# A change to a kernel

A Trainium2 kernel in raw Bass. Each change is traced through the code before it is run; then its result is given, and at the end why.

## The inputs

From the reference program:

~~~python
kernel_name = 'mk_recurrent_d1_jaxref_r4_0fa64e'
~~~

The reference program's inputs, by name, type and shape:

~~~text
L0_attn_x: float32 [8, 512, 256]
L0_attn_Wq: float32 [256, 256]
L0_attn_Wk: float32 [256, 256]
L0_attn_Wv: float32 [256, 256]
L0_attn_Wo: float32 [256, 256]
L0_attn_Wf: float32 [16, 256]
L0_attn_delta: float32 [16]
L0_attn_norm_weight: float32 [256]
L0_ffn_gate_w: float32 [8, 256]
L0_ffn_w_gate: float32 [8, 1024, 256]
L0_ffn_w_up: float32 [8, 1024, 256]
L0_ffn_w_down: float32 [8, 256, 1024]
~~~

## The kernel

This version passes the check below. Parts that the changes do not touch are left out, as marked.

~~~python
from contextlib import ExitStack
import numpy as np
import concourse.bass as bass
from concourse import mybir
ALU = mybir.AluOpType
ACT = mybir.ActivationFunctionType
AX = mybir.AxisListType
F32 = mybir.dt.float32
F32R = mybir.dt.float32r
I32 = mybir.dt.int32
U32 = mybir.dt.uint32
P = 128
B, N, D = 8, 512, 256
H, HD = 16, 16
E, I = 8, 1024
CAP = N // E * 2
TPB = N // P
NT = B * TPB
KD = D // P
NL = E + H
NLP = 32
HH = H // KD
# ... lines 23 to 26 left out
MI = I // P
# ... lines 28 to 31 left out
TOPK_ROUND = 8
def f32(ap):
    return ap.bitcast(F32)
def spread(ap, n):
    return ap.unsqueeze(len(ap.shape)).broadcast_to([*ap.shape, n])
def build(nc, x, w_attn, w_logit, delta, norm_w, w_experts, out):
    xn_dram = nc.dram_tensor("xn_dram", [B * N, D], F32, kind="Internal").ap()
    xt_dram = nc.dram_tensor("xt_dram", [B, P, KD * N], F32, kind="Internal").ap()
    qk_dram = nc.dram_tensor("qk_dram", [2, 2, 2, D, N], F32, kind="Internal").ap()
    lb_tiles = nc.dram_tensor("lb_tiles", [NT, H, P], F32, kind="Internal").ap()
    s_dram = nc.dram_tensor("s_dram", [B, P, TPB * D], F32, kind="Internal").ap()
    ffn_dram = nc.dram_tensor("ffn_dram", [B * N, D], F32, kind="Internal").ap()
    x_tiles = x.rearrange("(t p) d -> p t d", p=P)
    xn_tiles = xn_dram.rearrange("(t p) d -> p t d", p=P)
    with ExitStack() as whole:
        def sb_in(stack):
            return lambda name, shape, dt=F32: stack.enter_context(nc.sbuf_tensor(name, shape, dt))
        def ps_in(stack):
            return lambda name, shape: stack.enter_context(nc.psum_tensor(name, shape, F32))
        def sems_in(stack):
            def make(*names):
                made = [stack.enter_context(nc.semaphore(n)) for n in names]
                return made if len(made) > 1 else made[0]
            return make
        def pair_in(stack):
            make = sems_in(stack)
            return lambda name: [make(f"{name}0"), make(f"{name}1")]
        makers = (sb_in, ps_in, sems_in, pair_in)
        sb = sb_in(whole)
        d_out = sems_in(whole)("d_out")
# ... lines 62 to 70 stand in the diff
        exp_tot = sb("exp_tot", [P, KD, NT])
        block_mask = sb("block_mask", [P, G4, 2, HD])
        one_col = sb("one_col", [P, 1])
        v_pad = sb("v_pad", [P, TPB, HH, 3, HD])
        arena = sb("arena", [P, NT * D], F32R)
        fixed = (q_stacks(arena), v_pad, block_mask, one_col)
        qs1, xg, small = sb("qs1", [P, KD, N]), sb("xg", [P, TPB, D]), sb("small", [P, TPB * D])
        logits = qs1[:, :, :].rearrange("p k n -> p (k n)")[:, 0:NT * NL].rearrange("p (t n) -> p t n", n=NL)
        turned = (xg[:, :, :].rearrange("p t d -> p (t d)"), small)
        tri, ones = sb("tri", [P, P]), sb("ones", [P, P])
        head_rows = sb("head_rows", [H, KD, P])
        delta_row = sb("delta_row", [P, H])
        xt_stored = pair_in(whole)("xt_stored")
        normalise(nc, stage_of(makers), x_tiles, xn_tiles, xt_dram, w_attn, w_logit, delta, norm_w, ident, tri, ones,
                  head_rows, delta_row, logits, turned, xt_stored, attn_w, wo_r, arena, fixed)
        mixed(nc, stage_of(makers), x, out, xn_dram, xt_dram, qk_dram, lb_tiles, s_dram, ffn_dram, w_experts, d_out,
              ident, tri, ones, head_rows, delta_row, logits, qs1, xg, small, xt_stored, aff_t, top_val, top_at,
              neg_lb, exp_rest, exp_tot, attn_w, wo_r, topk, arena, fixed)
# ... lines 89 to 96 left out
def normalise(nc, stage, x_tiles, xn_tiles, xt_dram, w_attn, w_logit, delta, norm_w, ident, tri, ones, head_rows,
              delta_row, logits, turned, xt_stored, attn_w, wo_r, arena, fixed):
    stack, sb, ps, sem, pair = stage
    SHARED = range(3, B)
    SLOTS = 4
    KEPT = 2
    with stack:
# ... lines 104 to 117 left out
        t_ps = [ps(f"t_ps{s}", [P, KD, N]) for s in range(2)]
        l_ps = [ps(f"l_ps{s}", [P, 512]) for s in range(2)]
        lt_ps = [ps(f"lt_ps{s}", [P, 512]) for s in range(2)]
        x_in = [sem(f"x_in{b}") for b in range(B)]
        w_in, consts, setup = sem("w_in"), sem("consts"), sem("setup")
        w_hi, w_lo, wo_scaled = sem("w_hi"), sem("w_lo"), sem("wo_scaled")
        st, aggr, var_done, root, nw = sem("st"), sem("aggr"), sem("var_done"), sem("root"), sem("nw")
        xn_done = [sem(f"xn_done{b}") for b in range(B)]
        xn_stored = [sem(f"xn_stored{s}") for s in range(SLOTS)]
        t_done, t_read, kept_hi, kept_lo = pair("t_done"), pair("t_read"), sem("kept_hi"), sem("kept_lo")
# ... lines 128 to 130 left out
        with nc.Block() as block:
# ... lines 132 to 148 left out
            def _(pool):
                pool.memset(ident[:, :], 0.0).then_inc(consts, 1)
# ... lines 151 to 154 left out
                pool.affine_select(out=ident[:, :], in_=ident[:, :], compare_op=ALU.not_equal, fill=1.0,
# ... lines 156 to 176 left out
                def finish_root(g):
                    r = slice(g * 2 * TPB, (g + 1) * 2 * TPB)
                    pool.wait_ge(root, g + 1)
                    for k in range(2):
# ... lines 181 to 183 left out
                        pool.tensor_tensor(newton[:, r], rstd[:, r], rstd[:, r], ALU.mult).then_inc(nw, 1)
                        pool.wait_ge(nw, at + 1)
                        pool.tensor_tensor(newton[:, r], newton[:, r], var[:, r], ALU.mult).then_inc(nw, 1)
                        pool.wait_ge(nw, at + 2)
                        pool.tensor_scalar(newton[:, r], newton[:, r], -0.5, 1.5, ALU.mult, ALU.add).then_inc(nw, 1)
                        pool.wait_ge(nw, at + 3)
                        pool.tensor_tensor(rstd[:, r], rstd[:, r], newton[:, r], ALU.mult).then_inc(nw, 1)
                    pool.wait_ge(nw, 10 * g + 8)
                    pool.tensor_tensor(shift[:, r], rstd[:, r], mv[:, r, 0], ALU.mult).then_inc(nw, 1)
                    pool.wait_ge(nw, 10 * g + 9)
                    pool.tensor_scalar(shift[:, r], shift[:, r], -1.0, None, ALU.mult).then_inc(nw, 1)
# ... lines 195 to 200 left out
                for b in range(KEPT):
                    pool.wait_ge(kept_hi, b + 1)
                    pool.tensor_tensor(xt_at[b][:, LO, :, :], turned[b][:, :].rearrange("p (k n) -> p k n", k=KD),
                                       f32(xt_at[b][:, HI, :, :]), ALU.subtract).then_inc(kept_lo, 1)
                pool.wait_ge(w_hi, 2)
                for n in (1, 0, 2):
                    pool.tensor_tensor(attn_w[:, LO, n, :, :], w_raw[:, n, :, :], f32(attn_w[:, HI, n, :, :]),
                                       ALU.subtract).then_inc(w_lo, 1)
                pool.tensor_tensor(wo_r[:, LO, :, :], w_raw[:, 3, :, :], f32(wo_r[:, HI, :, :]),
                                   ALU.subtract).then_inc(w_lo, 1)
            @block.scalar
            def _(act):
# ... lines 213 to 216 left out
                def roots(g):
                    r = slice(g * 2 * TPB, (g + 1) * 2 * TPB)
                    act.wait_ge(var_done, g + 1)
                    act.activation(rstd[:, r], var[:, r], ACT.Abs_reciprocal_sqrt).then_inc(root, 1)
                def scaled(b):
# ... lines 222 to 226 left out
                    for t in range(TPB // parts(b)):
                        tile = b * TPB + t
                        ins = act.activation(xn[s][:, t, :], x_all[:, tile, :], ACT.Identity,
                                             scale=rstd[:, tile:tile + 1], bias=shift[:, tile:tile + 1])
                    ins.then_inc(xn_done[b], 1)
# ... lines 232 to 267 left out
            def _(dve):
# ... lines 269 to 272 left out
                def variances(g):
# ... lines 274 to 278 left out
                    dve.tensor_scalar(var[:, first:last], mv[:, first:last, 1], LN_EPS, None, ALU.add)\
                       .then_inc(var_done, 1)
                def scaled(b):
# ... lines 282 to 286 left out
                    for t in range(TPB // 2, TPB):
                        tile = b * TPB + t
                        ins = dve.tensor_scalar(xn[s][:, t, :], x_all[:, tile, :], mv[:, tile, 0:1],
                                                rstd[:, tile:tile + 1], ALU.subtract, ALU.mult)
                    ins.then_inc(xn_done[b], 1)
# ... lines 292 to 303 left out
                for g in range(3):
# ... lines 305 to 307 left out
                    if g == 1:
                        dve.wait_ge(w_in, 64)
                        for k in range(KD):
                            dve.tensor_scalar(w_raw[:, 3, k, :], w_raw[:, 3, k, :], norm_col[:, k:k + 1], None,
                                              ALU.mult).then_inc(wo_scaled, 1)
# ... lines 313 to 330 left out
            def _(pe):
                pe.wait_ge(consts, 8)
                def turn(b):
# ... lines 334 to 339 left out
                    for k in range(KD):
                        for t in range(TPB):
                            mm = pe.transpose(t_ps[s][:, k, t * P:(t + 1) * P], xn[b % SLOTS][:, t, k * P:(k + 1) * P],
                                              ident[:, :])
                    mm.then_inc(t_done[s], 1)
                def project(b):
# ... lines 346 to 349 left out
                    for k in range(KD):
                        for t in range(TPB):
                            at = slice(k * N + t * P, k * N + (t + 1) * P)
                            mm = pe.matmul(l_ps[s][t * NLP:(t + 1) * NLP, 0:P], wl[:, k, :], turned[s][:, at],
                                           start=(k == 0), stop=(k == KD - 1), skip_group_check=True)
                    mm.then_inc(l_done[s], 1)
                def turn_back(b):
# ... lines 357 to 360 left out
                    pe.transpose(lt_ps[s][:, 0:P], l_sb[s][:, :], ident[:, :]).then_inc(lt_done[s], 1)
# ... lines 362 to 369 left out
def top_step(dve, topk, n, aff_t, top_val, top_at):
    r, step = n // 3, n % 3
    at = slice(r * TOPK_ROUND, (r + 1) * TOPK_ROUND)
    if n:
        dve.wait_ge(topk, n)
    if step == 0:
        dve.max(top_val[:, at], aff_t[:, :]).then_inc(topk, 1)
    elif step == 1:
        dve.max_index(top_at[:, at], top_val[:, at], aff_t[:, :]).then_inc(topk, 1)
    else:
        dve.match_replace(aff_t[:, :], top_val[:, at], aff_t[:, :], -1.0).then_inc(topk, 1)
def mixed(nc, stage, x, out, xn_dram, xt_dram, qk_dram, lb_tiles, s_dram, ffn_dram, w_experts, d_out, ident, tri, ones,
          head_rows, delta_row, logits, qs1, xg, small, xt_stored, aff_t, top_val, top_at, neg_lb, exp_rest, exp_tot,
          attn_w, wo_r, topk, arena, fixed):
    stack, sb, ps, sem, pair = stage
# ... lines 385 to 389 left out
    HALVES = B // TPB
    STEPS = HALVES * MI
    AHEAD = 8
    TS, XS = B * SB, E * STEPS
    LAST = AHEAD + XS + 1
    GATE, UP, DOWN = 0, KD * P, 2 * KD * P
    ROUNDS = CAP // TOPK_ROUND
# ... lines 397 to 399 left out
    FIRST = [("k", 0, 0), ("k", 0, 1), ("q", 0, 0), ("q", 0, 1), ("v", 0, 0)]
# ... lines 401 to 405 left out
    SPECIAL = {("gate", 3): ("top", 0, 0), ("gate", 5): ("x", 0, 0)}
# ... lines 407 to 415 left out
    order = {job: n for n, job in enumerate(FIRST)}
    for u in range(LAST):
        for where in ("gate", "down"):
            if job_of(where, u):
                order[job_of(where, u)] = len(order)
    IQ = {("k", 0): 0, ("k", 1): 1, ("q", 0): 2, ("q", 1): 3}
    def piece(first, words):
        return f32(arena[:, first:first + words])
    def by_tile(ap):
        return ap.rearrange("p (t h) -> p t h", h=H)
    with stack:
        xt = x_pieces(arena)
        s_at = [piece(1024 * b, 1024) for b in range(B)]
        k_st = [sb(f"k_st{s}", [3 * PAIR, NPAIR, P], F32R) for s in range(2)]
# ... lines 430 to 436 stand in the diff
        dec_both = sb("dec_both", [P, 2, G4, P])
        dec = [dec_both[:, s, :, :] for s in range(2)]
        state, sq = (small[:, n * D:(n + 1) * D].rearrange("p (k n) -> p k n", k=KD) for n in range(2))
        s_sb = [small[:, n * D:(n + 1) * D] for n in range(2, 4)]
        e_row = sb("e_row", [P, KD, N])
        ot = sb("ot", [P, 2, KD, P], F32R)
        peak = sb("peak", [P, NT])
        tot_t = sb("tot_t", [H, NT])
        ms = sb("ms", [P, NT])
        ln_ms = sb("ln_ms", [P, NT])
        r0 = sb("r0", [P, NT])
        r1 = sb("r1", [P, NT])
        r2 = sb("r2", [P, NT])
        w_raw = [sb(f"w_raw{s}", [P, BW]) for s in range(2)]
        w_r = sb("w_r", [P, MI, 2, BW], F32R)
        xgt = sb("xgt", [P, 2, KD, B * CAP], F32R)
        sg = sb("sg", [P, 512])
        hid_r = [sb(f"hid_r{s}", [P, 2, 512], F32R) for s in range(2)]
        y_sb = sb("y_sb", [P, TPB, D])
        gate_all = sb("gate_all", [P, E, B])
        idx_all = sb("idx_all", [P, E, B], I32)
        batch_base = sb("batch_base", [P, B, E])
        f_at = [f32(w_r[:, b, :, :]).rearrange("p l n -> p (l n)")[:, 0:TPB * D] for b in range(B)]
        x_at = [t[:, :, :].rearrange("p a b -> p (a b)") for t in (qs[0], qs[1], lb_row[0], lb_row[1], k_f, xg)] \
# ... lines 461 to 467 stand in the diff
        lf, tot = c1, en
        lb = by_tile(sg[:, :])
        lbt = lb_row[1][:, TPB:2 * TPB, :]
        g_row = [e_row[:, :, :].rearrange("p k n -> p (k n)"), small[:, :]]
        g_ps = ps("g_ps", [P, 512])
        up_ps = [ps(f"up_ps{s}", [P, 512]) for s in range(2)]
        y_ps = ps("y_ps", [P, TPB, D])
        a_ps = ps("a_ps", [P, G4, P])
        o_ps = ps("o_ps", [P, 512])
        m_ps = ps("m_ps", [P, 512])
        o_both = o_ps[:, 0:D].rearrange("p (k n) -> p k n", k=KD)
# ... lines 479 to 485 stand in the diff
        xt_in, row_in, lb_in, masked = pair("xt_in"), sem("row_in"), pair("lb_in"), sem("masked")
        st_in, qk_out, qk_th, qk_hi, lo_done = pair("st_in"), pair("qk_out"), sem("qk_th"), sem("qk_hi"), sem("lo_done")
        e_done, a_done, a_read, av_done = sem("e_done"), sem("a_done"), sem("a_read"), sem("av_done")
        row_exp, qs_done, inter_done = sem("row_exp"), sem("qs_done"), sem("inter_done")
        s_step, s_done, o_sq, o_hi, o_lo = sem("s_step"), sem("s_done"), sem("o_sq"), sem("o_hi"), sem("o_lo")
        s_out = pair("s_out")
        zero_set, zeroed, base_set = sem("zero_set"), sem("zeroed"), sem("base_set")
        w_in, w_hi, w_lo = pair("w_in"), sem("w_hi"), sem("w_lo")
        gathered, x_hi, scattered, y_read = sem("gathered"), sem("x_hi"), sem("scattered"), sem("y_read")
        g_done, sg_done, t_done = sem("g_done"), sem("sg_done"), sem("t_done")
        up_done, h_done, hh_done, hl_done, dn_done = (sem("up_done"), sem("h_done"), sem("hh_done"),
                                                      sem("hl_done"), sem("dn_done"))
        r_step, x_in, s_in = sem("r_step"), sem("x_in"), sem("s_in")
        f_in, g2_done, c_step, o_done, o_out = sem("f_in"), sem("g2_done"), sem("c_step"), sem("o_done"), sem("o_out")
        f_in = [sem(f"f_in{b}") for b in range(B)]
        def block_of(u):
            m = u % SB - 2
            n = u // SB * MI + m
            return n if 0 <= m < MI and n < E * MI else None
        with nc.Block() as block:
            @block.sync
            def _(sp):
                def load_x(b):
# ... lines 509 to 511 left out
                    sp.wait_ge(m_done, order["v", b - 2, 1] + 1)
# ... lines 513 to 539 left out
                def load_stacks(ch):
# ... lines 541 to 546 left out
                    cols = slice(c * P, (c + 1) * P)
# ... lines 548 to 555 left out
                def store_s(ch):
                    sp.wait_ge(m_read, order["y", ch // TPB, ch % TPB] + 1)
                    c = ch % TPB
                    sp.dma_start(s_dram[ch // TPB, :, c * D:(c + 1) * D], s_sb[ch % 2]).then_inc(s_out[ch % 2], 16)
                def fetch_x(b):
                    sp.dma_start(x_at[b].rearrange("p (t d) -> p t d", t=TPB),
                                 x[b * N:(b + 1) * N, :].rearrange("(t p) d -> p t d", p=P)).then_inc(x_in, 16)
# ... lines 563 to 566 left out
                def fetch_f(b):
                    sp.dma_start(f_at[b].rearrange("p (t d) -> p t d", t=TPB),
                                 ffn_dram[b * N:(b + 1) * N, :].rearrange("(t p) d -> p t d", p=P)).then_inc(f_in[b], 16)
                def store_out(b):
                    sp.wait_ge(o_done, b + 1)
                    sp.dma_start(out[b * N:(b + 1) * N, :].rearrange("(t p) d -> p t d", p=P),
# ... lines 573 to 591 left out
                for u in range(LAST):
                    b, at = u // SB, u % SB
                    if u >= 1 and block_of(u - 1) is not None and block_of(u - 1) + 2 < E * MI:
# ... lines 595 to 599 left out
                    if u == TS - SB + 2:
                        sp.wait_ge(m_done, order["v", B - 1, 1] + 1)
# ... lines 602 to 611 left out
                    if u == TS:
# ... lines 613 to 617 left out
                        sp.wait_ge(m_done, order["x", E - 1, 3] + 1)
# ... lines 619 to 623 left out
                    if u == TS + 3:
                        fetch_s(B - 1)
                        sp.wait_ge(scattered, 16 * TPB * (2 * E - 1))
# ... lines 627 to 634 left out
                sp.wait_ge(scattered, 16 * TPB * 2 * E)
# ... lines 636 to 641 left out
            def _(pool):
                def mask(n):
                    pool.wait_ge(lb_in[n % 2], 16 * (n // 2 + 1))
                    pool.affine_select(out=lb_row[n % 2][:, :, :], in_=lb_row[n % 2][:, :, :], compare_op=ALU.is_ge, fill=MASKED,
                                       base=0, pattern=[[0, HH], [1, P]], channel_multiplier=-1).then_inc(masked, 1)
                def low(n):
                    pool.wait_ge(w_hi, n + 1)
                    pool.tensor_tensor(w_r[:, n % MI, LO, :], w_raw[n % 2][:, :], f32(w_r[:, n % MI, HI, :]),
                                       ALU.subtract).then_inc(w_lo, 1)
                def x_low(b):
                    pool.wait_ge(xt_hi, b - 1)
# ... lines 653 to 659 stand in the diff
                    if half == 1:
                        pool.wait_ge(m_done, order["x", e, 1] + 1)
                    elif e >= 1:
                        pool.wait_ge(m_done, order["x", e - 1, 3] + 1)
                    for t in range(TPB):
                        b = half * TPB + t
                        pool.indirect_dma_start(
                            out=xg[:, t, :], out_offset=None, in_=xn_dram[:, :],
                            in_offset=bass.IndirectOffsetOnAxis(ap=idx_all[:, e, b:b + 1], axis=0))\
                            .then_inc(gathered, 16)
                def scatter(n):
                    e, half = n // HALVES, n % HALVES
# ... lines 672 to 674 left out
                    for t in range(TPB):
                        b = half * TPB + t
                        pool.indirect_dma_start(
                            out=ffn_dram[:, :],
                            out_offset=bass.IndirectOffsetOnAxis(ap=idx_all[:, e, b:b + 1], axis=0),
                            in_=y_sb[:, t, :], in_offset=None, compute_op=ALU.add).then_inc(scattered, 16)
                pool.tensor_tensor(z, logits[:, :, E:NL], delta_row[:, :].unsqueeze(1).broadcast_to([P, NT, H]),
                                   ALU.add).then_inc(chain, 1)
                pool.iota(batch_base[:, :, :], pattern=[[N, B], [0, E]], base=0, channel_multiplier=0,
                          allow_small_or_imprecise_dtypes=True).then_inc(base_set, 1)
                def low_part(i):
                    which, m = (k_f, i) if i < 2 else (qs[0], i - 2)
                    pool.wait_ge(qk_hi, i + 1)
                    pool.tensor_tensor(qk_r[i % 2][:, LO, :], which[:, m, :], f32(qk_r[i % 2][:, HI, :]),
                                       ALU.subtract).then_inc(lo_done, 1)
                pool.wait_ge(a_step, 2)
                pool.tensor_scalar(u_sum, en, 1.0, None, ALU.add).then_inc(chain, 1)
                pool.wait_ge(chain, 2)
                pool.tensor_scalar(c1, u_sum, -1.0, None, ALU.add).then_inc(chain, 1)
                pool.wait_ge(chain, 3)
                pool.tensor_tensor(c1, en, c1, ALU.subtract).then_inc(chain, 1)
# ... lines 696 to 698 left out
                pool.tensor_tensor(c1, c1, ru, ALU.mult).then_inc(chain, 1)
                pool.tensor_tensor(z, z, ln_u, ALU.subtract).then_inc(chain, 1)
                pool.wait_ge(chain, 7)
                pool.tensor_tensor(lf, z, c1, ALU.subtract).then_inc(chain, 1)
# ... lines 703 to 705 left out
                pool.tensor_tensor(exp_rest[:, :, :], tot, lb, ALU.subtract).then_inc(chain, 1)
# ... lines 707 to 710 left out
                for u in range(LAST):
# ... lines 712 to 718 left out
                    if u % SB == SB - 1 and u // SB + 1 < E:
                        gather(u // SB + 1, 0)
                    if u % SB == MI and u // SB < E:
# ... lines 722 to 724 left out
                    if block_of(u) is not None:
                        low(block_of(u))
                scatter(2 * E - 1)
                pool.wait_ge(scattered, 16 * TPB * 2 * E)
            @block.scalar
            def _(act):
                def evacuate(job):
                    kind, b, m = job
                    n = order[job]
                    if kind in ("k", "q"):
                        act.wait_ge(m_done, n + 1)
                        act.activation(th[:, :], m_ps[:, :], ACT.Tanh, scale=0.5).then_inc(qk_th, 1)
                    elif kind == "v":
                        act.wait_ge(m_done, n + 1)
                        act.activation(v_pad[:, 2 * m:2 * m + 2, :, 0:3:2, :].rearrange("p c r s d -> p (c r) s d"),
                                       m_ps[:, :].rearrange("p (r s d) -> p r s d", s=2, d=HD), ACT.Copy)\
                           .then_inc(m_read, 1)
                    elif kind == "x":
                        half, kk = m // 2, m % 2
                        act.wait_ge(m_done, n + 1)
                        if b >= 1:
                            act.wait_ge(up_done, (b - 1) * STEPS + (half + 1) * MI)
                        act.activation(xgt[:, HI, kk, half * 512:(half + 1) * 512], m_ps[:, :], ACT.Copy)\
                           .then_inc(x_hi, 1)
                    elif kind == "y":
                        ch = b * TPB + m
                        act.wait_ge(m_done, n + 1)
                        if ch >= 2:
                            act.wait_ge(s_out[ch % 2], 16 * (ch // 2))
                        act.activation(s_sb[ch % 2], m_ps[:, 0:D], ACT.Copy)
                        act.activation(ms[:, ch:ch + 1], m_ps[:, D:D + 1], ACT.Copy).then_inc(m_read, 1)
                def split(job):
                    kind, b, m = job
                    if kind in ("k", "q"):
                        n = 4 * b + IQ[kind, m]
                        whole = k_f if kind == "k" else qs[b % 2]
                        act.wait_ge(m_read, order[job] + 1)
# ... lines 762 to 764 left out
                def decays(t):
# ... lines 766 to 769 left out
                    for j in range(G4):
                        h = g * G4 + j
                        ins = act.activation(dec[p][:, j, :], lb_row[t // 2 % 2][:, h % HH, :], ACT.Exp,
                                             bias=neg_lb[:, ch, h:h + 1])
                    ins.then_inc(e_done, 1)
# ... lines 775 to 777 left out
                def o_halves(ch):
                    act.wait_ge(av_done, NG * (ch + 1))
                    if ch >= 1:
                        act.wait_ge(m_done, order["y", (ch - 1) // TPB, (ch - 1) % TPB] + 1)
# ... lines 782 to 792 left out
                act.wait_ge(soft, 2)
                act.activation(aff, aff, ACT.Exp).then_inc(aff_exp, 1)
# ... lines 795 to 872 left out
            def _(dve):
                def evacuate(job):
                    kind, b, m = job
                    n = order[job]
                    if kind in ("k", "q"):
                        whole = k_f if kind == "k" else qs[b % 2]
                        dve.wait_ge(qk_th, 4 * b + IQ[kind, m] + 1)
                        dve.scalar_tensor_tensor(out=whole[:, m, :], in0=th[:, :], scalar=1.0, in1=m_ps[:, :],
                                                 op0=ALU.add, op1=ALU.mult).then_inc(m_read, 1)
                    elif kind == "kt":
                        dve.wait_ge(m_done, n + 1)
                        if b == 0 and m == 0:
                            dve.wait_ge(a_step, 10)
                        dve.scalar_tensor_tensor(
                            out=kd[:, :].rearrange("p (h d) -> p h d", h=H),
                            in0=m_ps[:, 0:D].rearrange("p (h d) -> p h d", h=H), scalar=0.5,
                            in1=spread(exp_rest[:, b * TPB + m, :], HD), op0=ALU.mult, op1=ALU.mult)\
                           .then_inc(m_read, 1)
                    elif kind == "u":
                        advance(b, m, n)
                    elif kind == "x":
                        half, kk = m // 2, m % 2
                        dst = slice(half * 512, (half + 1) * 512)
                        dve.wait_ge(x_hi, 4 * b + m + 1)
                        dve.tensor_tensor(xgt[:, LO, kk, dst], m_ps[:, :], f32(xgt[:, HI, kk, dst]), ALU.subtract)\
                           .then_inc(m_read, 1)
# ... lines 899 to 909 stand in the diff
                    at = 3 * b + c
                    dve.wait_ge(m_done, n + 1)
                    dve.wait_ge(inter_done, at)
                    if b == 0 and c == 0:
                        for s in range(2):
                            dve.wait_ge(xt_stored[s], 16 * (B // 2 - 1))
                    if c == 0:
                        dve.tensor_tensor(state, new, pairs, ALU.mult).then_inc(m_read, 1)
                        dve.sem_inc(s_done, 1)
                        return
                    dve.wait_ge(s_done, at)
                    for kk in range(KD):
                        ins = dve.scalar_tensor_tensor(
                            out=state[:, kk, :], in0=state[:, kk, :], scalar=exp_tot[:, kk, b * TPB + c:b * TPB + c + 1],
                            in1=new[:, kk, :], op0=ALU.mult, op1=ALU.add)
                    ins.then_inc(m_read, 1)
                    dve.wait_ge(m_read, n + 1)
                    dve.tensor_tensor(state, state, pairs, ALU.mult).then_inc(s_done, 1)
                def split(job):
                    kind, b, m = job
                    if kind in ("k", "q"):
                        n = 4 * b + IQ[kind, m]
                        whole = k_f if kind == "k" else qs[b % 2]
                        if b >= 1:
                            dve.wait_ge(qk_hi, n + 1)
                            dve.tensor_tensor(qk_r[n % 2][:, LO, :], whole[:, m, :], f32(qk_r[n % 2][:, HI, :]),
                                              ALU.subtract).then_inc(lo_done, 1)
                        if IQ[kind, m] == 3:
                            dve.wait_ge(row_exp, b + 1)
                            dve.wait_ge(lo_done, n + 1)
                            dve.scalar_tensor_tensor(out=qs[b % 2][:, :, :], in0=qs[b % 2][:, :, :], scalar=0.5, in1=e_row[:, :, :],
                                                     op0=ALU.mult, op1=ALU.mult).then_inc(qs_done, 1)
                def score(t):
                    p = t % 2
                    dve.wait_ge(a_done, t + 1)
                    dve.wait_ge(e_done, t + 1)
                    dve.scalar_tensor_tensor(out=dec[p], in0=a_ps[:, :, :], scalar=0.25, in1=dec[p],
                                             op0=ALU.mult, op1=ALU.mult).then_inc(a_read, 1)
                def gated(n):
                    e, half = n // HALVES, n % HALVES
# ... lines 950 to 956 stand in the diff
                        ins = dve.tensor_scalar(y_sb[:, t, :], y_ps[:, t, :], gate_all[:, e, b:b + 1], None, ALU.mult)
                        if t % 2 == 1:
                            ins.then_inc(y_read, 1)
                def combine(f):
                    if f == 0:
                        dve.wait_ge(x_in, 16 * B)
                        dve.wait_ge(s_in, 16 * B)
                    dve.wait_ge(g2_done, f + 1)
                    g, scales = g_row[f % 2], r2 if f < F_EARLY else r1
                    if f < F_EARLY:
                        dve.scalar_tensor_tensor(out=g, in0=g, scalar=1.0, in1=f_at[f],
                                                 op0=ALU.add, op1=ALU.mult).then_inc(c_step, 1)
                        dve.wait_ge(c_step, 2 * f + 1)
                    for t in range(TPB):
                        at = slice(t * D, (t + 1) * D)
                        tile = f * TPB + t
                        ins = dve.scalar_tensor_tensor(out=g[:, at], in0=g[:, at], scalar=scales[:, tile:tile + 1],
                                                       in1=s_at[f][:, at], op0=ALU.mult, op1=ALU.mult)
                    ins.then_inc(c_step, 1)
                    dve.wait_ge(c_step, f + min(f, F_EARLY - 1) + 2)
                    dve.tensor_tensor(x_at[f], g, x_at[f], ALU.add).then_inc(o_done, 1)
                def newton(step):
                    if step == 0:
                        dve.tensor_scalar(ms[:, :], ms[:, :], 1.0 / D, RMS_EPS, ALU.mult, ALU.add).then_inc(r_step, 1)
                        return
                    dve.wait_ge(r_step, 3)
                    dve.tensor_tensor(r1[:, :], r0[:, :], r0[:, :], ALU.mult).then_inc(r_step, 1)
                    dve.wait_ge(r_step, 4)
                    dve.tensor_tensor(r1[:, :], r1[:, :], ms[:, :], ALU.mult).then_inc(r_step, 1)
                    dve.wait_ge(r_step, 5)
                    dve.tensor_scalar(r1[:, :], r1[:, :], -0.5, 1.5, ALU.mult, ALU.add).then_inc(r_step, 1)
                    dve.wait_ge(r_step, 6)
                    dve.tensor_tensor(r1[:, :], r1[:, :], r0[:, :], ALU.mult).then_inc(r_step, 1)
                    dve.wait_ge(r_step, 7)
                    dve.tensor_scalar(r2[:, :], r1[:, :], 0.5, None, ALU.mult).then_inc(r_step, 1)
                    dve.wait_ge(r_step, 8)
                def search(first, rounds):
                    for n in range(3 * first, 3 * (first + rounds)):
                        top_step(dve, topk, n, aff_t, top_val, top_at)
                router = logits[:, :, 0:E]
                dve.tensor_reduce(peak[:, :], router, AX.X, ALU.max).then_inc(soft, 1)
                dve.wait_ge(soft, 1)
                dve.tensor_tensor(aff, router, spread(peak[:, :], E), ALU.subtract).then_inc(soft, 1)
                dve.wait_ge(aff_exp, 1)
                dve.tensor_reduce(peak[:, :], aff, AX.X, ALU.add).then_inc(soft, 1)
# ... lines 1002 to 1012 stand in the diff
                    search(done, rounds)
                    done += rounds
                    evacuate(job)
                search(done, BESIDE_JOB[-1])
                done += BESIDE_JOB[-1]
                for u in range(LAST):
                    n = u - AHEAD
                    first, second = job_of("gate", u), job_of("down", u)
                    if 0 <= n < XS:
                        dve.wait_ge(sg_done, n + 1)
                        dve.scalar_tensor_tensor(out=sg[:, :], in0=sg[:, :], scalar=1.0, in1=g_ps[:, :],
                                                 op0=ALU.add, op1=ALU.mult).then_inc(t_done, 1)
                    if first:
                        evacuate(first)
                    if 0 <= n < XS:
                        dve.wait_ge(up_done, n + 1)
                        dve.wait_ge(t_done, n + 1)
                        dve.tensor_tensor(up_ps[n % 2][:, :], sg[:, :], up_ps[n % 2][:, :], ALU.mult).then_inc(h_done, 1)
                    if u < TS:
                        score(u)
                    if first:
                        split(first)
                    if 0 <= n < XS:
                        dve.wait_ge(hh_done, n + 1)
                        dve.tensor_tensor(hid_r[n % 2][:, LO, :], up_ps[n % 2][:, :], f32(hid_r[n % 2][:, HI, :]),
                                          ALU.subtract).then_inc(hl_done, 1)
                    if u % NG == 0 and NG <= u <= TS:
                        dve.wait_ge(o_hi, u // NG)
                        dve.tensor_tensor(ot[:, LO, :, :], o_both, f32(ot[:, HI, :, :]), ALU.subtract).then_inc(o_lo, 1)
                    if u in BESIDE_STEP:
                        search(done, BESIDE_STEP[u])
# ... lines 1044 to 1050 stand in the diff
                        gated(n // MI - 1)
                    if second:
                        evacuate(second)
                        split(second)
                    if u == TS + 1:
                        dve.wait_ge(m_read, order["y", B - 1, TPB - 1] + 1)
                        newton(0)
                    if u == TS + 2:
                        newton(1)
                    if 0 <= u - TS - 5 < F_EARLY:
                        combine(u - TS - 5)
# ... lines 1062 to 1064 left out
            def _(pe):
                def make(job):
                    kind, b, m = job
                    n = order[job]
                    if n:
                        pe.wait_ge(m_read, n)
                    if kind in ("k", "q"):
# ... lines 1072 to 1074 left out
                        for j, (wp, xp) in enumerate(PASSES):
                            for kk in range(KD):
                                mm = pe.matmul(m_ps[:, :], attn_w[:, wp, sec, kk, m * P:(m + 1) * P], xt[b % 2][:, xp, kk, :],
                                               start=(j == 0 and kk == 0),
                                               stop=(j == len(PASSES) - 1 and kk == KD - 1))
                    elif kind == "v":
                        for c in range(2):
                            at = slice((2 * m + c) * P, (2 * m + c + 1) * P)
                            for j, (xp, wp) in enumerate(PASSES):
                                for kk in range(KD):
                                    mm = pe.matmul(m_ps[:, c * D:(c + 1) * D], xt[b % 2][:, xp, kk, at], attn_w[:, wp, 2, kk, :],
                                                   start=(c == 0 and j == 0 and kk == 0),
                                                   stop=(j == len(PASSES) - 1 and kk == KD - 1), skip_group_check=True)
                    elif kind == "kt":
                        for kk in range(KD):
                            mm = pe.transpose(m_ps[:, kk * P:(kk + 1) * P], k_f[:, kk, m * P:(m + 1) * P], ident[:, :])
                    elif kind == "u":
                        for kk in range(KD):
                            mm = pe.matmul(m_ps[:, kk * P:(kk + 1) * P], kd[:, kk * P:(kk + 1) * P],
                                           v_pad[:, m, kk * G4:(kk + 1) * G4, 0:3:2, :], start=True, stop=True)
                    elif kind == "x":
                        half, kk = m // 2, m % 2
                        pe.wait_ge(gathered, 16 * TPB * (2 * b + half + 1))
                        for t in range(TPB):
                            mm = pe.transpose(m_ps[:, t * P:(t + 1) * P], xg[:, t, kk * P:(kk + 1) * P], ident[:, :])
                    elif kind == "y":
                        pe.wait_ge(o_lo, b * TPB + m + 1)
                        for j, (xp, wp) in enumerate(PASSES):
                            for kk in range(KD):
                                pe.matmul(m_ps[:, 0:D], ot[:, xp, kk, :], wo_r[:, wp, kk, :], start=(j == 0 and kk == 0),
                                          stop=(j == len(PASSES) - 1 and kk == KD - 1))
                        for kk in range(KD):
                            mm = pe.matmul(m_ps[:, D:D + 1], sq[:, kk, :], one_col[:, :], start=(kk == 0),
# ... lines 1108 to 1115 stand in the diff
                    if g == 0:
                        pe.wait_ge(st_in[ch % 2], 16 * LOADS * (ch // 2 + 1))
                    if t >= 1:
                        pe.wait_ge(a_read, t)
                    for j in range(G4 // 2):
                        r = g * G4 // 2 + j
                        mm = pe.matmul(a_ps[:, 2 * j:2 * j + 2, :], k_st[ch % 2][:, r, :], q_st[ch % 2][:, r, :, :],
                                       start=(j == 0), stop=True, skip_group_check=True)
                    mm.then_inc(a_done, 1)
                def values(t):
                    ch, g, p = t // NG, t % NG, t % 2
                    b, c, kk, late = ch // TPB, ch % TPB, g // 2, g % 2
                    if g == 0:
                        pe.wait_ge(m_read, order["v", b, c // 2] + 1)
                        if ch >= 1:
                            pe.wait_ge(o_lo, ch)
                        if c >= 1:
                            pe.wait_ge(s_done, 3 * b + c)
                            pe.wait_ge(qs_done, b + 1)
                            for k in range(KD):
                                mm = pe.matmul(o_ps[:, k * P:(k + 1) * P], state[:, k, :],
                                               qs[b % 2][:, k, c * P:(c + 1) * P], start=(k == 0), stop=False,
                                               skip_group_check=True)
                            mm.then_inc(inter_done, 1)
                    pe.wait_ge(a_read, t + 1)
                    for j in range(G4):
                        pads = v_pad[:, c, kk * G4 + j, :, :].rearrange("p a d -> p (a d)")
                        mm = pe.matmul(o_ps[2 * HD * j:2 * HD * (j + 1), kk * P:(kk + 1) * P],
                                       pads[:, late * HD:late * HD + 2 * HD], dec[p][:, j, :],
                                       start=(c == 0 and late == 0), stop=(late == 1), skip_group_check=True)
                    mm.then_inc(av_done, 1)
                def gate_up(n, sec, bank):
                    half, m = n // MI % HALVES, n % MI
                    for j, (a, b) in enumerate(PASSES):
                        for k in range(KD):
                            at = sec + k * P
                            mm = pe.matmul(bank[:, :], w_r[:, m, a, at:at + P], xgt[:, b, k, half * 512:(half + 1) * 512],
                                           start=(j == 0 and k == 0), stop=(j == len(PASSES) - 1 and k == KD - 1))
                    return mm
                def gate(n):
                    e, half, m = n // STEPS, n // MI % HALVES, n % MI
                    if half == 0:
                        pe.wait_ge(w_lo, e * MI + m + 1)
                    if m == 0:
                        pe.wait_ge(m_read, order["x", e, 2 * half + 1] + 1)
# ... lines 1161 to 1167 left out
                def down(n):
                    p, m = n % 2, n % MI
                    pe.wait_ge(hl_done, n + 1)
                    for j in range(TPB):
                        if m == 0 and j % 2 == 0 and n >= MI:
                            pe.wait_ge(y_read, 2 * (n // MI - 1) + j // 2 + 1)
                        for q, (a, b) in enumerate(PASSES):
                            mm = pe.matmul(y_ps[:, j, :], hid_r[p][:, a, j * P:(j + 1) * P], w_r[:, m, b, DOWN:DOWN + D],
                                           start=(m == 0 and q == 0 and j % 2 == 0),
                                           stop=(m == MI - 1 and q == len(PASSES) - 1), skip_group_check=True)
                    mm.then_inc(dn_done, 1)
# ... lines 1179 to 1187 stand in the diff
                pe.wait_ge(chain, 8)
                pe.matmul(lb_ps[:, :], tri[:, :], flat, start=True, stop=True).then_inc(lb_summed, 1)
                pe.matmul(tot_ps, ones[:, :], flat, start=True, stop=True).then_inc(tot_summed, 1)
                for t in range(NT):
                    mm = pe.matmul(head_ps[0:H, t:t + 1], lf[:, t, :], ones[:, 0:1], start=True, stop=True)
                mm.then_inc(tot_summed, 1)
                make(FIRST[3])
                pe.wait_ge(a_step, 6)
                for k in range(KD):
                    mm = pe.matmul(head_ps[:, (k + 1) * NT:(k + 2) * NT], head_rows[:, k, :], tot_t[:, :],
                                   start=True, stop=True)
                mm.then_inc(head_tot, 1)
                for g in range(TPB):
                    mm = pe.transpose(lbt_ps[:, g * P:(g + 1) * P], lb[:, g * 8:(g + 1) * 8, :]
                                      .rearrange("p t h -> p (t h)"), ident[:, :])
                mm.then_inc(lb_turned, 1)
# ... lines 1204 to 1224 left out
def kernel(L0_attn_x, L0_attn_Wq, L0_attn_Wk, L0_attn_Wv, L0_attn_Wo, L0_attn_Wf, L0_attn_delta,
# ... lines 1226 to 1241 left out
    w_experts = np.stack([
        np.concatenate([blocks(L0_ffn_w_gate[e]), blocks(L0_ffn_w_up[e]),
                        np.asarray(L0_ffn_w_down[e]).T.reshape(MI, P, D)], 2) for e in range(E)], 0)
    arrays = {
        "x": np.asarray(L0_attn_x).reshape(B * N, D),
# ... lines 1247 to 1256 left out
    out = nc.dram_tensor("out", (B * N, D), F32, kind="ExternalOutput").ap()
    build(nc, out=out, **aps)
    result = run_bass_kernel_spmd(nc, [arrays], core_ids=[0])
    return result.results[0]["out"].reshape(B, N, D)
~~~

## The check

Each version is built for the chip and then run in the instruction-level simulator with its race detector on. The run must end, and the outputs must be finite and agree with the reference within bounds. A version can fail by a data race, a semaphore race, a deadlock, NaN or inf, wrong values, a read of memory that it has not written, or a refusal by the build. The simulator fills memory that was never written with NaN and refuses most reads of bytes that still belong to an earlier tile.

## Change 1, to the kernel above

~~~diff
--- before.py
+++ after.py
@@ -62,9 +62,9 @@
         ident = sb("ident", [P, P])
         wo_r = sb("wo_r", [P, 2, KD, D], F32R)
         attn_w = sb("attn_w", [P, 2, 3, KD, D], F32R)
-        aff_t = sb("aff_t", [B * E, N])
-        top_val = sb("top_val", [B * E, CAP])
-        top_at = sb("top_at", [B * E, CAP], U32)
+        aff_t = sb("aff_t", [2 * B * E, N // 2])
+        top_val = sb("top_val", [2 * B * E, CAP])
+        top_at = sb("top_at", [2 * B * E, CAP], U32)
         topk = sems_in(whole)("topk")
         neg_lb = sb("neg_lb", [P, NT, H])
         exp_rest = sb("exp_rest", [P, NT, H])
@@ -430,7 +430,8 @@
         qs = [sb("qs0", [P, KD, N]), qs1]
         qk_r = [sb(f"qk_r{s}", [P, 2, N], F32R) for s in range(2)]
         lb_row = [sb(f"lb_row{s}", [P, HH, P]) for s in range(2)]
-        top_idx = sb("top_idx", [B * E, CAP])
+        top_idx = sb("top_idx", [2 * B * E, CAP])
+        top_rev = sb("top_rev", [2 * B * E, CAP])
         k_f = sb("k_f", [P, KD, N])
         th = sb("th", [P, N])
         kd = sb("kd", [P, D])
@@ -461,7 +462,9 @@
             + [dec_both[:, :, :, :].rearrange("p a b c -> p (a b c)"),
                v_pad[:, :, :, :, :].rearrange("p a b c d -> p (a b c d)")[:, 0:TPB * D]]
         aff = qs1[:, :, :].rearrange("p k n -> p (k n)")[:, NT * NL:NT * (NL + E)].rearrange("p (t e) -> p t e", e=E)
-        aff_c = kd[:, :].rearrange("p (c b e) -> p c b e", c=TPB, b=B)
+        aff_c = kd[:, :].rearrange("p (c h b e) -> p h b c e", c=2, h=2, b=B)
+        late, best, apart, near, val_a, val_b, at_a, at_b = (qs1[:, 0, n * B * E:(n + 1) * B * E]
+                                                             .rearrange("p (b e) -> p b e", b=B) for n in range(8))
         z, en, u_sum, ln_u = (by_tile(lb_row[n // 2][:, n % 2 * 4:n % 2 * 4 + 4, :].rearrange("p a b -> p (a b)"))
                               for n in range(4))
         c1, ru = (by_tile(dec[n].rearrange("p a b -> p (a b)")) for n in range(2))
@@ -479,7 +482,7 @@
         aff_ps, lb_ps = up_ps
         tot_ps, lbt_ps = (y_ps[:, 2 * n:2 * n + 2, :].rearrange("p t d -> p (t d)") for n in range(2))
         head_ps = g_ps
-        m_done, m_read = sem("m_done"), sem("m_read")
+        m_done, m_read, merge = sem("m_done"), sem("m_read"), sem("merge")
         soft, aff_exp, aff_turned = sem("soft"), sem("aff_exp"), sem("aff_turned")
         chain, a_step, lb_summed, tot_summed = sem("chain"), sem("a_step"), sem("lb_summed"), sem("tot_summed")
         head_tot, lb_turned, xt_hi, xt_lo = sem("head_tot"), sem("lb_turned"), sem("xt_hi"), sem("xt_lo")
@@ -653,7 +656,7 @@
                     pool.tensor_tensor(xt[b % 2][:, LO, :, :], f32(xt[b % 2][:, LO, :, :]), f32(xt[b % 2][:, HI, :, :]),
                                        ALU.subtract).then_inc(xt_lo, 1)
                 def gather(e, half):
-                    pool.wait_ge(m_read, order["top", 0, 0] + 1)
+                    pool.wait_ge(topk, 3 * ROUNDS + 2)
                     if e == 0 and half == 0:
                         for s in range(2):
                             pool.wait_ge(xt_stored[s], 16 * (B // 2 - 1))
@@ -899,11 +902,20 @@
                     elif kind == "top":
                         dve.wait_ge(m_done, n + 1)
                         dve.wait_ge(base_set, 1)
-                        dve.tensor_scalar(gate_all[:, :, :].rearrange("p e b -> p b e"),
-                                          m_ps[:, 0:B * E].rearrange("p (b e) -> p b e", b=B), 0.5, None, ALU.mult)
-                        dve.tensor_tensor(idx_all[:, :, :].rearrange("p e b -> p b e"),
-                                          m_ps[:, B * E:2 * B * E].rearrange("p (b e) -> p b e", b=B),
-                                          batch_base[:, :, :], ALU.add).then_inc(m_read, 1)
+                        dve.tensor_copy(qs1[:, 0, 4 * B * E:8 * B * E], m_ps[:, 0:4 * B * E]).then_inc(m_read, 1)
+                        dve.wait_ge(m_read, n + 1)
+                        dve.tensor_tensor(late, val_b, val_a, ALU.is_gt).then_inc(merge, 1)
+                        dve.scalar_tensor_tensor(out=apart, in0=at_b, scalar=float(N // 2), in1=at_a,
+                                                 op0=ALU.add, op1=ALU.subtract).then_inc(merge, 1)
+                        dve.tensor_tensor(near, at_a, batch_base[:, :, :], ALU.add).then_inc(merge, 1)
+                        dve.tensor_tensor(best, val_a, val_b, ALU.max).then_inc(merge, 1)
+                        dve.wait_ge(merge, 2)
+                        dve.tensor_tensor(apart, late, apart, ALU.mult).then_inc(merge, 1)
+                        dve.wait_ge(merge, 4)
+                        dve.tensor_scalar(gate_all[:, :, :].rearrange("p e b -> p b e"), best, 0.5, None, ALU.mult)
+                        dve.wait_ge(merge, 5)
+                        dve.tensor_tensor(idx_all[:, :, :].rearrange("p e b -> p b e"), near, apart, ALU.add)\
+                           .then_inc(topk, 1)
                 def advance(b, c, n):
                     pairs = block_mask[:, :, :, :].rearrange("p j s d -> p (j s d)").unsqueeze(1).broadcast_to([P, KD, P])
                     new = m_ps[:, 0:D].rearrange("p (k n) -> p k n", k=KD)
@@ -950,7 +962,7 @@
                     dve.wait_ge(dn_done, (n + 1) * MI)
                     if n == 0:
                         dve.wait_ge(zeroed, 16 * B)
-                        dve.wait_ge(m_read, order["top", 0, 0] + 1)
+                        dve.wait_ge(topk, 3 * ROUNDS + 2)
                     dve.wait_ge(scattered, 16 * TPB * n)
                     for t in range(TPB):
                         b = half * TPB + t
@@ -1002,11 +1014,14 @@
                 dve.wait_ge(soft, 3)
                 dve.reciprocal(peak[:, :], peak[:, :]).then_inc(soft, 1)
                 dve.wait_ge(soft, 4)
-                dve.tensor_tensor(aff_c.rearrange("p c b e -> p b c e"), aff.rearrange("p (b c) e -> p b c e", c=TPB),
-                                  spread(peak[:, :].rearrange("p (b c) -> p b c", c=TPB), E), ALU.mult).then_inc(soft, 1)
+                for h in range(2):
+                    c = slice(2 * h, 2 * h + 2)
+                    ins = dve.tensor_tensor(aff_c[:, h, :, :, :], aff.rearrange("p (b c) e -> p b c e", c=TPB)[:, :, c, :],
+                                            spread(peak[:, :].rearrange("p (b c) -> p b c", c=TPB)[:, :, c], E), ALU.mult)
+                ins.then_inc(soft, 1)
                 evacuate(FIRST[0])
                 dve.wait_ge(aff_turned, 1)
-                dve.tensor_copy(aff_t[:, :], aff_ps[0:B * E, :]).then_inc(soft, 1)
+                dve.tensor_copy(aff_t[:, :], aff_ps[:, 0:N // 2]).then_inc(soft, 1)
                 dve.wait_ge(soft, 6)
                 done = 0
                 for job, rounds in zip(FIRST[1:], BESIDE_JOB):
@@ -1044,7 +1059,10 @@
                         done += BESIDE_STEP[u]
                         if done == ROUNDS:
                             dve.wait_ge(topk, 3 * ROUNDS)
-                            dve.tensor_copy(top_idx[:, :], top_at[:, :]).then_inc(topk, 1)
+                            low, high = slice(0, B * E), slice(B * E, 2 * B * E)
+                            dve.tensor_copy(top_idx[low, :], top_at[low, :])
+                            dve.tensor_copy(top_idx[high, :], top_at[high, ::-1])
+                            dve.tensor_copy(top_rev[high, :], top_val[high, ::-1]).then_inc(topk, 1)
                     if u == 2:
                         split(FIRST[3])
                     if n >= MI and n % MI == 0:
@@ -1108,8 +1126,9 @@
                                            stop=(kk == KD - 1))
                     elif kind == "top":
                         pe.wait_ge(topk, 3 * ROUNDS + 1)
-                        pe.transpose(m_ps[:, 0:B * E], top_val[:, :], ident[0:B * E, 0:B * E])
-                        mm = pe.transpose(m_ps[:, B * E:2 * B * E], top_idx[:, :], ident[0:B * E, 0:B * E])
+                        low, high = slice(0, B * E), slice(B * E, 2 * B * E)
+                        for n, (half, part) in enumerate(((top_val, low), (top_rev, high), (top_idx, low), (top_idx, high))):
+                            mm = pe.transpose(m_ps[:, n * B * E:(n + 1) * B * E], half[part, :], ident[part, part])
                     mm.then_inc(m_done, 1)
                 def scores(t):
                     ch, g = t // NG, t % NG
@@ -1179,9 +1198,8 @@
                 flat = lf.rearrange("p t h -> p (t h)")
                 make(FIRST[0])
                 pe.wait_ge(soft, 5)
-                for c in range(TPB):
-                    mm = pe.transpose(aff_ps[0:B * E, c * P:(c + 1) * P], aff_c[:, c, :, :].rearrange("p b e -> p (b e)"),
-                                      ident[:, :])
+                for c in range(2):
+                    mm = pe.transpose(aff_ps[:, c * P:(c + 1) * P], kd[:, c * P:(c + 1) * P], ident[:, :])
                 mm.then_inc(aff_turned, 1)
                 make(FIRST[1])
                 make(FIRST[2])
~~~

### Trace

1. Hunks in order (B*E = 64, CAP = 128, ROUNDS = 16, N//2 = 256).
- `aff_t` becomes [128, 256]; `top_val` and `top_at` become [128, 128].
- `top_idx` becomes [128, 128]; `top_rev` [128, 128] is new.
- `aff_c` is a new view of `kd`; eight scratch views `late` to `at_b` lie in `qs1[:, 0, 0:512]`.
- New semaphore `merge`.
- Pool `gather` waits `topk >= 50` in place of `m_read`.
- DVE "top" evacuation copies `m_ps[:, 0:256]` to `qs1`, merges, and increments `topk`.
- `gated(0)` waits `topk >= 50`.
- Affinities are written in two ops; `aff_t` is copied from `aff_ps[:, 0:256]`.
- Three copies fill `top_idx` and `top_rev`; only the last increments `topk`.
- PE "top": four transposes into `m_ps`, two from partitions 0-63 and two from 64-127.
- PE: two affinity transposes from `kd`.

2. Layout. `kd` column = c*128 + h*64 + b*8 + e. `aff_c[:, h]` is [p, b, c, e] and takes tiles 2h and 2h+1 of batch b. Each operand has three free dims. Transpose c places column (h, b, e) on partition h*64 + b*8 + e, at `aff_ps` columns c*128 + p. Row (h, b, e), column j therefore holds token h*256 + j, which agrees with `scalar=float(N // 2)`. Both ops together cover all 256 columns of `kd`. `ins.then_inc(soft, 1)` sits on the second, so `soft` still reaches 5 and 6, and `pe.wait_ge(soft, 5)` precedes the transposes. `aff_t` is fully written behind `dve.wait_ge(aff_turned, 1)`.

3. Merge values. Sixteen rounds take the top 128 of each 256-token half in descending order. With A descending and B reversed, max(A[i], B[127-i]) for i = 0..127 is the top 128 of the union. Index: `near + late*apart`. For late = 0 this is at_a + 512b; for late = 1 it is at_b + 256 + 512b. For b = 7, at_b = 255 the result is 4095, the last row of `xn_dram`. Slot order differs from a sorted list, but gather, gate and scatter all use slot p of `idx_all` and `gate_all`, and indices stay unique in a batch for each expert. `m_ps` blocks n = 0..3 land in views 4..7 as val_a, val_b, at_a, at_b, matching the tuple order. Values agree.

4. `topk` counts. The search gives 48, the copies 49, the merge 50. PE waits 49; Pool and `gated` wait 50. Each value has one possible incrementer, all on DVE. The copies read `top_val` and `top_at` behind `dve.wait_ge(topk, 3 * ROUNDS)`. They write disjoint regions, and `top_rev[high]` is the only part of `top_rev` that PE reads. No cycle arises: `gather(0, 0)` needs 50, which needs `m_done` of "top" at u = 3, which needs 49 from DVE, the same dependency chain that the removed `m_read` wait had.

5. `merge` counts: late 1, apart 2, near 3, best 4, apart*late 5. The multiply waits 2, the gate op waits 4, the index op waits 5, which covers `near` and `apart`. The copy into views 4..7 is closed by `dve.wait_ge(m_read, n + 1)`. `gate_all` has no increment of its own; it precedes the op that raises `topk` to 50, and `gated(0)` waits for 50. The Trainium skill, page "PSUM — Partial Sum Buffer", gives the VectorE queue as strict FIFO. All SBUF inputs start at partition 0. `m_read` still gets one increment for the job, now earlier, and `m_ps` is not read after it.

6. Is `qs1[:, 0, 0:512]` free at u = 3? Earlier it holds `logits` (columns 0:768 of the flat view). DVE's reads of `router` end before `soft` = 2. Pool reads `logits[:, :, E:NL]` into `z` with `chain` = 1. That feeds `lf` (`chain` 8), `tot_summed`, then ACT steps up to `a_step`, and `score(0)` waits `e_done`, whose `decays` read `neg_lb`. The ACT lines of that chain are left out; the printed `dve.wait_ge(a_step, 10)` in the first "kt" job and `pe.wait_ge(chain, 8)` point to an order, and no fault is shown here.

7. Later use of `qs1` as `qs[1]`. The job ("q", 1, 0) writes `whole[:, 0, :]` on DVE after `dve.wait_ge(qk_th, ...)`. Its step is set in `job_of`, lines left out. If it came before u = 3, the scratch would overwrite q of batch 1 while in use; if after, it follows the merge in DVE order, and the PE chain through `m_read` and "x" job (`gathered`, hence `topk` 50) at u = 5 orders it. The printed lines do not decide this; u = 3 is early in batch 0, whose q lives in `qs0`.

8. The four PE transposes. n = 0: `top_val[0:64]`, `ident[0:64, 0:64]`, out `m_ps[:, 0:64]`. n = 1: `top_rev[64:128]`, `ident[64:128, 64:128]`, out `m_ps[:, 64:128]`. n = 2: partitions 0-63, out 128:192. n = 3: partitions 64-127, out 192:256. Each operand pair starts at one partition, 0 or 64, which is a legal row position, and `ident[high, high]` is a 64×64 identity. The contraction is 64 rows, so n = 0, 2 use the row tile at 0 and n = 1, 3 the row tile at 64.

9. Where do they write? `m_ps` is [128, 512] fp32, 2048 bytes per partition, one bank. All four outputs span 128 partitions, so all four quadrants of that bank, at bytes 0-255, 256-511, 512-767, 768-1023. What orders n = 0 against n = 1? The loop has one wait, `pe.wait_ge(topk, 3 * ROUNDS + 1)`, before it, and one increment, `mm.then_inc(m_done, 1)`, after it. The Trainium skill, page "TensorE: Matmul & The Clock Gate", states that matmuls in distinct row groups run concurrently, a few ns apart, although they start and end in program order. The PSUM page states that different row tiles cannot access one bank at the same time, that software must synchronise them, and that two such writes into one bank and quadrant raise the collision error even though both come from TensorE. Disjoint columns do not help, since the guard is by bank and quadrant. The old code used partitions 0-63 for both transposes, a single row tile. The new n = 1 write overlaps n = 0 in the same bank with no semaphore between them: a PSUM bank conflict.

10. Remaining places. SBUF: `aff_t` drops from 2048 to 1024 bytes per partition and `top_rev` adds 512, so use falls. PSUM is unchanged. One semaphore is added to the second stage; the total cannot be formed from the printed lines. The `::-1` reads use step -1 on an SBUF source with a different destination tensor; how the builder treats a negative slice is not printed, and the verdict does not rest on it. The affinity transposes use 128 rows each, one tile.

11. Weighing. Layout, merge arithmetic and semaphore counts close. The reuse of `qs1` is undecided by printed lines and only possible. The conflict of step 9 is present in every schedule, at job "top" in step u = 3: transposes from row tiles 0 and 64 write bank `m_ps` with nothing between them. The version is expected to fail there with a PSUM bank conflict, a data race.

Verdict before the run: it fails with a data race (chance of passing: 30 in 100).

### Result

The version failed with a data race.

~~~text
PsumBankConflict: PSUM bank conflict (core 0): PE WRITE(m_ps) and the earlier PE WRITE(m_ps) both use PSUM bank 7, partitions 0-31, and nothing orders them: the earlier instruction is PE instruction #245 and engine PE is only synchronized with PE instructions through #244. PSUM collision: two Tensor Engine matmuls from different row tiles (stationary operands at SBUF partitions 0 and 64, tiling mode 64x128) write the same PSUM bank quadrant (partitions 0-127 and 0-127) without ordering. The PE array runs different row tiles of one tiling mode concurrently; on trn2 this is NRT error 1004 (PSUM_COLLISION) at 4 or more fp32 columns per matmul and silently wrong sums at 1-2 columns.
Prior Instruction I-6899 :  PE Matmult wait:S[topk]>=49 out=[dt.float32@m_ps_set:[[512, 128], [1, 64]]] in=[dt.float32@ident_set:[[128, 64], [1, 64]], dt.float32@top_val_set:[[128, 64], [1, 128]]] start_tensor_calc=True stop_tensor_calc=True is_transpose=True tile_size=(64, 128) tile_position=(0, 0) 
Current Instruction I-6900 :  PE Matmult out=[dt.float32@m_ps_set+64:[[512, 128], [1, 64]]] in=[dt.float32@ident_set+8256:[[128, 64], [1, 64]], dt.float32@top_rev_set+8192:[[128, 64], [1, 128]]] start_tensor_calc=True stop_tensor_calc=True is_transpose=True tile_size=(64, 128) tile_position=(64, 0) 
~~~

## Trying a fix

Step 9 found it: I-6899 and I-6900 are transposes n = 0 and n = 1, from `top_val` at partition 0 and `top_rev` at 64, both into `m_ps`, bank 7. One full-height row tile is needed; filling `top_rev`'s low half supplies it for values, and `top_idx` already fits.

~~~diff
--- before.py
+++ after.py
@@ -1063,4 +1063,5 @@
                             dve.tensor_copy(top_idx[low, :], top_at[low, :])
                             dve.tensor_copy(top_idx[high, :], top_at[high, ::-1])
+                            dve.tensor_copy(top_rev[low, :], top_val[low, :])
                             dve.tensor_copy(top_rev[high, :], top_val[high, ::-1]).then_inc(topk, 1)
                     if u == 2:
@@ -1127,7 +1128,6 @@
                     elif kind == "top":
                         pe.wait_ge(topk, 3 * ROUNDS + 1)
-                        low, high = slice(0, B * E), slice(B * E, 2 * B * E)
-                        for n, (half, part) in enumerate(((top_val, low), (top_rev, high), (top_idx, low), (top_idx, high))):
-                            mm = pe.transpose(m_ps[:, n * B * E:(n + 1) * B * E], half[part, :], ident[part, part])
+                        pe.transpose(m_ps[:, 0:2 * B * E], top_rev[:, :], ident[:, :])
+                        mm = pe.transpose(m_ps[:, 2 * B * E:4 * B * E], top_idx[:, :], ident[:, :])
                     mm.then_inc(m_done, 1)
                 def scores(t):
~~~

Both transposes now contract all 128 partitions, so no two row tiles meet in bank 7. Columns 0:128 still hold val_a and val_b, and 128:256 at_a and at_b. The added copy precedes the increment to 49, and every partition of `top_rev` is written. No count or allocation changes. The remaining risk is the scratch in `qs1`, whose ordering against `logits` and batch 1's q rests partly on left-out lines. Chance of passing: 85 in 100.

The patched version passed the check.

The run confirms that the patched version passes the check; it was not run on a chip. The patch cures the fault: both transposes use all 128 partitions, hence one row tile, and no wait is added. It costs one more DVE copy and gives up the four half-height transposes; the merge stays. A full-height row tile was one way to cure it, not the only one as the note before the run puts it: a semaphore between the row tiles or separate banks would order or part the writes too. The affinity transposes already take 128 rows, so no other transpose that the change touches needs mending. The copy and the transposes were not tested apart.

## Why change 1 failed

The deciding rule stands in the Trainium skill, page "PSUM — Partial Sum Buffer": TensorE writes from different row tiles of one tiling mode must not meet in one bank and quadrant without synchronisation, whatever their columns. Before the change both transposes of the "top" job read partitions 0-63, so one row tile made both writes and queue order was enough. On a chip the unpatched pair would do harm: at 64 fp32 columns per write, page and message give an error, not a wait.

The trace in hindsight. Steps 8 and 9 decided it, and they hold. The sum in step 10 also holds: `aff_t` gives back 1024 bytes per partition and `top_rev` takes 512, so the net is 512 less. Steps 6 and 7 rested on left-out lines (the ACT chain, `job_of`), and step 10 left the `::-1` reads and the semaphore total open. The patched version keeps the `qs1` scratch, the reversed reads and `merge` unchanged, so the check finds no second fault in them; that settles nothing about the chip.

To carry over. When a change makes TensorE transposes or matmuls read operands from different start partitions (0 and 64 here), check whether their outputs share a PSUM bank and quadrant. Disjoint columns and program order do not separate row tiles of one tiling mode; a semaphore between the writes, separate banks or quadrants, or operands that all use one row tile, as full-height ones do, each will.
